# A change to a kernel

A Trainium2 kernel in raw Bass. Each change is traced through the code before it is run; then its result is given, and at the end why.

## The inputs

From the reference program:

~~~python
kernel_name = 'mk_recurrent_d1_jaxref_r8_d548a4'
~~~

The reference program's inputs, by name, type and shape:

~~~text
L0_attn_X: float32 [4, 1024, 128]
L0_attn_Wq: float32 [128, 1024]
L0_attn_Wk: float32 [128, 1024]
L0_attn_Wv: float32 [128, 1024]
L0_attn_Wpost: float32 [1024, 128]
L0_ffn_weight: float32 [128, 128]
L0_ffn_bias: float32 [128]
~~~

## The kernel

This version passes the check below. Parts that the changes do not touch are left out, as marked.

~~~python
from contextlib import ExitStack
import concourse.bass as bass
from concourse import mybir
def gated_attention_kernel(nc, x, wq, wk, wv, wpost, ffn_w, ffn_b, ident_in, neg_eye_in, out):
    F32, F32R = mybir.dt.float32, mybir.dt.float32r
    ALU, ACT, AX = mybir.AluOpType, mybir.ActivationFunctionType, mybir.AxisListType
    P = 128
    B, S, D = x.shape
    HD = wq.shape[1]
    DH = 64
    HP = HD // (2 * DH)
    NP = B * HP
    NT = B * S // P
    KT = S // P
    HALF = 512
    NS = 2 * NP
    QT = HALF // P
    NB = S // P
    QBK = 4
    SQ = 32
    LN_EPS, Q_EPS, Q_MAX, QB = 1e-5, 1e-30, 7.5, 32
    max_d = nc.dram_tensor("max_scratch", (2 * (HALF // P), P // SQ, SQ), F32, kind="Internal").ap()
    sum_d = nc.dram_tensor("sum_scratch", (2, P // SQ, SQ, HALF // SQ), F32, kind="Internal").ap()
    inv_d = nc.dram_tensor("inv_scratch", (2, HALF), F32, kind="Internal").ap()
    att_d = nc.dram_tensor("att_scratch", (NP, P, S), F32, kind="Internal").ap()
    x_t = x.rearrange("b (t p) d -> p (b t) d", p=P)
    out_t = out.rearrange("b (t p) d -> p (b t) d", p=P)
    def extras(s, r):
        n, half = s // 2, s % 2
        before, behind = [], []
# ... lines 31 to 51 left out
        return before, behind
    def among(s, r):
        n = s // 2
        if s == 0:
            return (("q", 1, 0), ("k", 1, 0), ("k", 1, 1), ("q", 1, 1))[r]
        if s % 2 == 0 and n + 1 < NP and r < 3:
            return (("k", n + 1, 0), ("k", n + 1, 1), ("q", n + 1, 1))[r]
        if s % 2 == 1 and n + 2 < NP and r == 3:
            return ("q", n + 2, 0)
    def fills(s, r):
        if s == 0:
            return [(1 + k // 8, k % 8) for k in range(3 * r, 3 * r + 3)]
        at = (s + 1, 2 * r + 4) if r < 2 else (s + 2, 2 * r - 4)
        return [(at[0], at[1] + i) for i in (0, 1)] if at[0] < NS else []
    FILLS = [("v", 0, 0), ("v", 0, 1), ("turn", 0)]
    for s in range(NS):
        for r in range(4):
            FILLS += [among(s, r)] if among(s, r) else []
            for part in extras(s, r):
                FILLS += part
    PROJECTED = [among(s, r) for s in range(NS) for r in range(4) if among(s, r)]
    number = {use: i for i, use in enumerate(FILLS)}
    fill_number = {use: i for i, use in enumerate(u for u in FILLS if u[0] != "quant")}
    BY_VECTOR = ((0, 2, 4, 6), (0,))
    def by_vector(s, j):
        return 0 < s < NS - 1 and j in BY_VECTOR[s % 2]
    def order(s):
        return [j ^ 1 if by_vector(s, j - j % 2) else j for j in range(KT)]
    def exps_until(s, j):
        return KT * s + order(s).index(j) + 1
    def subtractions_until(s, j):
        done = sum(by_vector(e, i) for e in range(s) for i in range(KT))
        return done + sum(by_vector(s, i) for i in range(j + 1))
    own = [slice(0, DH), slice(DH, P)]
    halves = (slice(0, HALF), slice(HALF, S))
    with ExitStack() as ctx:
        sb = lambda n, s, d=F32: ctx.enter_context(nc.sbuf_tensor(n, s, d))
        sem = lambda n: ctx.enter_context(nc.semaphore(n))
        w_v = sb("w_v", [P, HD])
        xT = sb("xTs", [P, S])
        with ExitStack() as rounded:
            sbr = lambda n, s: rounded.enter_context(nc.sbuf_tensor(n, s, F32R))
# ... lines 94 to 103 left out
        ones_r, minus_r = sb("ones_r", [P, P], F32R), sb("minus_r", [P, P], F32R)
# ... lines 105 to 107 left out
        with ExitStack() as early:
            first_rows = early.enter_context(nc.sbuf_tensor("first_rows", [P, HALF], F32R))
# ... lines 110 to 118 left out
        neg_eye = sb("neg_eye", [P, QT])
# ... lines 120 to 142 left out
        TC = HALF // P
        NC = NT // TC
        scores = [ctx.enter_context(nc.psum_tensor(f"scores{u}", [P, 2, HALF], F32)) for u in (0, 1)]
        acc = ctx.enter_context(nc.psum_tensor("acc", [P, HALF], F32))
        peaks = ctx.enter_context(nc.psum_tensor("peaks", [P, 2, HALF], F32))
        extra = ctx.enter_context(nc.psum_tensor("extra", [P, HALF], F32))
# ... lines 149 to 154 left out
        inverse_ready, refined, xn_ready = sem("inverse_ready"), sem("refined"), sem("xn_ready")
        block_maxima, block_scales, block_inverses = sem("block_maxima"), sem("block_scales"), sem("block_inverses")
        xT_ready = sem("xT_ready")
        blocks_step, unscaled, quant_step, w_quantised = sem("blocks_step"), sem("unscaled"), sem("quant_step"), sem("w_quantised")
        att_loaded = [sem(f"att_loaded{k}") for k in range(NP - HP)]
        x_loaded_back = [sem(f"x_loaded_back{c}") for c in range(NC)]
        wp_loaded, gated, gelu_done = sem("wp_loaded"), sem("gated"), sem("gelu_done")
        post_done, post_read, res_step, result_done, written = (sem(k) for k in ("post_done", "post_read", "res_step", "result_done", "written"))
        consts_set = sem("consts_set")
        first_filled = sem("first_filled")
        extra_filled, extra_read = sem("extra_filled"), sem("extra_read")
        peaks_filled, peaks_read = sem("peaks_filled"), sem("peaks_read")
        maxima_ready, maxima_turned = sem("maxima_ready"), sem("maxima_turned")
        max_stored, max_loaded, rep_loaded = sem("max_stored"), sem("max_loaded"), sem("rep_loaded")
        subtracted = sem("subtracted")
        group_summed = sem("group_summed")
        sums_stored, sums_loaded = sem("sums_stored"), sem("sums_loaded")
        combined, flat_inverted = sem("combined"), sem("flat_inverted")
        inv_stored, inv_loaded = sem("inv_stored"), sem("inv_loaded")
        highs_ready, lows_ready = sem("highs_ready"), sem("lows_ready")
        x_rounded, w_rounded, first_split = sem("x_rounded"), sem("w_rounded"), sem("first_split")
        x_split, half_projected = sem("x_split"), sem("half_projected")
        scores_ready, probs_ready, probs_summed = sem("scores_ready"), sem("probs_ready"), sem("probs_summed")
        pv_done, acc_read = sem("pv_done"), sem("acc_read")
        normalised = sem("normalised")
        stored = [sem(f"stored{k}") for k in range(HP)]
        block = ctx.enter_context(nc.Block())
        N_SET = 8
        N_WARM = 18
        first = {("x", 0, 0): scores[0][:, 0, :], ("q", 0, 0): acc[:, :], ("k", 0, 0): extra[:, :],
                 ("x", 0, 1): scores[0][:, 1, :], ("q", 0, 1): scores[1][:, 0, :], ("k", 0, 1): scores[1][:, 1, :]}
        FIRST = list(first)
        FIRST_PEAKS = (0, 2, 4, 6, 1, 3, 5, 7)
        parts = [(0, 0, NB // 2), (0, NB // 2, NB // 2)] + [(b, 0, NB) for b in range(1, B)]
        def part_of(b, k):
            return k if b == 0 else b + 1
        def high_number(use):
            name, n, half = use
            return 4 * n + 1 + ([("q", 0), ("k", 0), ("q", 1), ("k", 1)] if n == 0 else [("q", 0), ("k", 0), ("k", 1), ("q", 1)]).index((name, half))
        def above(eng, s, value):
            if value > 0:
                eng.wait_ge(s, value)
        def is_filled(eng, use):
            if use in first:
                eng.wait_ge(first_filled, FIRST.index(use) + 1)
            else:
                eng.wait_ge(extra_filled, fill_number[use] + 1)
        def bank(use):
            return first.get(use, extra[:, :])
        def is_read(eng, use):
            eng.wait_ge(extra_read, number[use] + 1)
        @block.sync
        def _(sp):
            def load_x(b):
                sp.dma_start(x_in[:, :, :], x[b].rearrange("(t p) d -> p t d", p=P)).then_inc(x_loaded, 16)
# ... lines 210 to 212 left out
            for w, src in ((w_q, wq), (w_k, wk), (w_v, wv)):
                sp.dma_start(w[:, 0:P], src[:, 0:P]).then_inc(w0_loaded, 16)
            sp.dma_start(ffn_in, ffn_w).then_inc(ffn_w_loaded, 16)
            sp.dma_start(ident[:, :], ident_in).then_inc(ident_loaded, 16)
            for w, src in ((w_q, wq), (w_k, wk), (w_v, wv)):
                sp.dma_start(w[:, P:HD], src[:, P:HD]).then_inc(w_loaded, 16)
            sp.dma_start(neg_eye[:, :], neg_eye_in).then_inc(consts_loaded, 16)
            sp.dma_start(bias[:, :], ffn_b.rearrange("(a d) -> a d", a=1).broadcast_to([P, D])).then_inc(consts_loaded, 16)
            def load_next_x(b):
                sp.wait_ge(xn_ready, 2 * b)
                load_x(b)
            def store_att(s):
                p, cols = s // 2, halves[s % 2]
                sp.wait_ge(normalised, s + 1)
                sp.dma_start(att_d[p, :, cols], att[p % HP][:, cols]).then_inc(stored[p % HP], 16)
            def load_att(p):
                sp.dma_start(home[p], att_d[p, :, :]).then_inc(att_loaded[p], 16)
            def load_x_back(c):
                sp.dma_start(x_back[c].rearrange("p (t d) -> p t d", d=D), x_t[:, c * TC:(c + 1) * TC, :]).then_inc(x_loaded_back[c], 16)
            def store_maxima(s):
                sp.wait_ge(maxima_turned, s)
                above(sp, max_loaded, 32 * (s - 1))
                above(sp, rep_loaded, 16 * (s - 1))
                for g in range(P // SQ):
                    sp.dma_start(max_d[:, g, :], turned[g * SQ:g * SQ + 2 * QT, :]).then_inc(max_stored, 16)
            def load_maxima(s):
                sp.wait_ge(max_stored, 16 * (P // SQ) * s)
                above(sp, scores_ready, KT * (s - 1))
                for h in (0, 1):
                    sp.dma_start(max_rows[s % 2][h * DH:h * DH + 1, :].bitcast(F32),
                                 max_d[h * QT:(h + 1) * QT, :, :].rearrange("(a t) g q -> a (t g q)", a=1)).then_inc(max_loaded, 16)
                if not any(by_vector(s, j) for j in range(KT)):
                    return
                above(sp, subtracted, subtractions_until(s - 2, KT - 1))
                sp.dma_start(max_rep[s % 2][:, :, :].rearrange("p h q -> p (h q)"),
                             max_d.rearrange("(a c) g q -> a (c g q)", a=1).broadcast_to([P, 2 * HALF])).then_inc(rep_loaded, 16)
            def store_sums(s):
                sp.wait_ge(group_summed, s + 1)
                above(sp, sums_loaded, 32 * s)
                sp.dma_start(sum_d.rearrange("h g i b -> (g i) h b"), group_sums[:, :].rearrange("p (h b) -> p h b", h=2)).then_inc(sums_stored, 16)
            def load_sums(s):
                sp.wait_ge(sums_stored, 16 * (s + 1))
                for h in (0, 1):
                    sp.dma_start(sums[own[h], :, :], sum_d[h].rearrange("g i b -> g (i b)").rearrange("g (r c) -> r g c", r=DH)).then_inc(sums_loaded, 16)
            def store_inverse(s):
                sp.wait_ge(flat_inverted, s + 1)
                above(sp, inv_loaded, 32 * s)
                sp.dma_start(inv_d.rearrange("h (r c) -> (h r) c", r=DH), sums_flat[:, :]).then_inc(inv_stored, 16)
            def spread_inverse(s):
                sp.wait_ge(inv_stored, 16 * (s + 1))
                above(sp, normalised, s - 1)
                for h in (0, 1):
                    sp.dma_start(inv[s % 2][own[h], :], inv_d[h:h + 1, :].broadcast_to([DH, HALF])).then_inc(inv_loaded, 16)
            load_next_x(1)
            for s in range(NS - 1):
# ... lines 268 to 329 left out
        def _(pe):
# ... lines 331 to 333 left out
            def fill(use):
                if use in first:
                    return first[use], first_filled
                above(pe, extra_read, number[use])
                return extra[:, :], extra_filled
            def has_xT(b, half):
                if b == 0:
                    pe.wait_ge(xT_ready, half + 1)
                else:
                    is_read(pe, ("x", b, 1))
# ... lines 344 to 353 left out
            def projected(use, h, i):
                name, n, half = use
                at = (n % HP) * P
                w_hi, w_lo = (wq_hi, wq_lo) if name == "q" else (wk_hi, wk_lo)
                left, right = ((w_hi, xT_hi), (w_hi, xT_lo), (w_lo, xT_hi))[i]
                return mm(extra[:, :], left[own[h], at:at + P], right[own[h], halves[half]],
                          start=(h == 0 and i == 0), stop=(h == 1 and i == 2), tile_position=row[h])
            def project_v(use, tiles=range(QT)):
                _, n, half = use
                at = (n % HP) * P
                w, filled = fill(use)
                pe.wait_ge(w_loaded if n > 0 else w0_loaded, 48)
                has_xT(n // HP, 1)
                for t in tiles:
                    for h in (0, 1):
                        tokens = half * HALF + t * P + h * DH
                        last = mm(w[own[h], t * P:(t + 1) * P], xT[:, tokens:tokens + DH], w_v[:, at:at + P],
                                  start=True, stop=True, tile_position=col[h])
                if tiles[-1] == QT - 1:
                    last.then_inc(filled, 1)
            def transpose_x(use):
                _, b, half = use
                w, filled = fill(use)
                pe.wait_ge(xn_ready, half + 1 if b == 0 else 2 * b + 2)
                for t in range(QT):
                    for h in (0, 1):
                        last = mm(w[own[h], t * P:(t + 1) * P], xn[b][:, half * QT + t, own[h]], ident[:, :],
                                  start=True, stop=True, tile_position=col[h])
                last.then_inc(filled, 1)
            def turn(use):
                w, filled = fill(use)
                pe.wait_ge(maxima_ready, use[1] + 1)
                for h in (0, 1):
                    last = mm(w[own[h], 0:P], maxes[:, h, :], ident[:, :], start=True, stop=True, tile_position=col[h])
                last.then_inc(filled, 1)
            def turn_square(use, src):
                w, filled = fill(use)
                if use[0] == "w":
# ... lines 392 to 397 left out
            def ffn(use):
                w, filled = fill(use)
                is_read(pe, ("turn_x", use[1]))
                for h in (0, 1):
                    last = mm(w[own[h], 0:D], quant_T[:, own[h]], ffn_wT[:, :], start=True, stop=True, tile_position=col[h])
                last.then_inc(filled, 1)
            def run(use):
                kind = use[0]
                if kind in ("q", "k"):
                    project(use)
                elif kind == "v":
                    project_v(use)
                elif kind == "x":
                    transpose_x(use)
                elif kind == "turn":
                    turn(use)
                elif kind == "turn_x":
                    turn_square(use, quant[use[1] % 2][:, :])
                elif kind == "quant":
                    pass
                elif kind == "w":
                    turn_square(use, ffn_wq)
                else:
                    ffn(use)
            def peak_ready(s, f):
                if f < 2 - s % 2:
                    pe.wait_ge(highs_ready, 4 * (s // 2) + 2 + f + 2 * (s % 2))
                above(pe, peaks_read, 8 * s + f)
            def peaked(s, f, h):
                z, t, keys = (s // 2) % 2, (s % 2) * QT + f // 2, halves[f % 2]
                return mm(peaks[:, h, :], q_hi[z][own[h], t * P:(t + 1) * P], k_hi[z][own[h], keys],
                          start=True, stop=True, tile_position=row[h])
            def peak(s, f):
                peak_ready(s, f)
                peaked(s, f, 0)
                peaked(s, f, 1).then_inc(peaks_filled, 1)
            def scored(s, j, h, i):
                z, qs, ks = (s // 2) % 2, halves[s % 2], slice(j * P, (j + 1) * P)
                w = scores[j % 2]
                if i < 3:
                    left, right = ((k_hi, q_hi), (k_hi, q_lo), (k_lo, q_hi))[i]
                    return mm(w[:, h, :], left[z][own[h], ks], right[z][own[h], qs], start=(i == 0),
                              stop=(i == 2 and by_vector(s, j)), tile_position=row[h])
                if s == 0 and j == 0:
                    is_read(pe, ("turn", 0))
                elif s > 0:
                    pe.wait_ge(max_loaded, 32 * s)
                sign, rows = (minus_r, max_rows[s % 2]) if s > 0 else (ones_r, first_rows)
                return mm(w[:, h, :], sign[own[h], :], rows[own[h], :], start=False, stop=True, tile_position=row[h])
            def score(s, j, use=None, at=None):
                if j == 0 and s == 0:
                    pe.wait_ge(peaks_read, 8)
                if j == 0 and s < 2:
                    pe.wait_ge(lows_ready, 4)
                elif j == 0:
                    is_read(pe, ("kq"[s % 2], s // 2, 1))
                last_s, last_j = (s, j - 2) if j > 1 else (s - 1, KT - 2 + j)
                if last_s >= 0 and by_vector(last_s, last_j):
                    pe.wait_ge(subtracted, subtractions_until(last_s, last_j))
                elif last_s >= 0:
                    pe.wait_ge(probs_ready, exps_until(last_s, last_j))
                if use is None:
                    for i in range(3 if by_vector(s, j) else 4):
                        for h in (0, 1):
                            last = scored(s, j, h, i)
                else:
                    above(pe, extra_read, number[use])
                    if use[1] // HP == 0:
                        pe.wait_ge(first_split, 3)
                    else:
                        pe.wait_ge(x_split, 2 * (use[1] // HP) - 1 + use[2])
                    for i in range(3):
                        first_half = projected(use, 0, i)
                        scored(s, j, 1, i)
                    first_half.then_inc(half_projected, 1)
                    scored(s, j, 0, 0)
                    scored(s, j, 1, 3)
                    scored(s, j, 0, 1)
                    peak_ready(*at)
                    peaked(*at, 1)
                    pe.wait_ge(half_projected, PROJECTED.index(use) + 1)
                    projected(use, 1, 0)
                    scored(s, j, 0, 2)
                    projected(use, 1, 1)
                    last = scored(s, j, 0, 3)
                    projected(use, 1, 2).then_inc(extra_filled, 1)
                    peaked(*at, 0).then_inc(peaks_filled, 1)
                last.then_inc(scores_ready, 1)
            def weigh(s, k):
                j = order(s)[k]
                if k == 0:
                    above(pe, acc_read, s)
                    is_read(pe, ("v", s // 2, 1))
                pe.wait_ge(probs_ready, 8 * s + k + 1)
                for h in (0, 1):
                    last = mm(acc[own[h], :], vals[(s // 2) % 2][:, j, own[h]], probs[j][:, h, :],
                              start=(k == 0), stop=(k == KT - 1), tile_position=col[h])
                last.then_inc(pv_done, 1)
            def first_peak(i):
                f = FIRST_PEAKS[i]
                keys = halves[f % 2]
                pe.wait_ge(highs_ready, 2 if f % 2 == 0 else 4)
                above(pe, peaks_read, i - 1)
                for h in (0, 1):
                    last = mm((peaks if i % 2 == 0 else scores[0])[:, h, :], q_hi[0][own[h], f // 2 * P:(f // 2 + 1) * P],
                              k_hi[0][own[h], keys], start=True, stop=True, tile_position=row[h])
                last.then_inc(peaks_filled, 1)
            pe.wait_ge(consts_set, N_SET)
            for _ in range(N_WARM):
                mm(peaks[:, 0, :], ones_r[:, :], max_rows[0][:, :], start=True, stop=True)
            pe.wait_ge(ident_loaded, 16)
            transpose_x(("x", 0, 0))
            project(("q", 0, 0))
            project(("k", 0, 0))
            transpose_x(("x", 0, 1))
            first_peak(0)
            pe.wait_ge(xT_ready, 2)
            first_peak(1)
            project(("q", 0, 1))
            first_peak(2)
            project(("k", 0, 1))
            pe.wait_ge(lows_ready, 2)
            for i in range(3, 7):
                first_peak(i)
                project_v(("v", 0, 0), range(i - 3, i - 2))
            project_v(("v", 0, 1), range(0, 1))
            first_peak(7)
            project_v(("v", 0, 1), range(1, QT))
            turn(("turn", 0))
            for s in range(NS):
                for r in range(4):
                    before, behind = extras(s, r)
                    todo = fills(s, r)
                    for at in todo[:1]:
                        peak(*at)
                    score(s, 2 * r)
                    score(s, 2 * r + 1, among(s, r), todo[1] if among(s, r) else None)
                    for at in todo[1:2] if among(s, r) is None else ():
                        peak(*at)
                    for use in before:
                        run(use)
                    if r > 0:
                        weigh(s, 2 * r - 2)
                        weigh(s, 2 * r - 1)
                    elif s > 0:
                        weigh(s - 1, 6)
                        weigh(s - 1, 7)
                    for at in todo[2:3]:
                        peak(*at)
                    for use in behind:
                        run(use)
                    for at in todo[3:]:
                        peak(*at)
            weigh(NS - 1, 6)
            weigh(NS - 1, 7)
            def post(p, half):
                b, h = p // HP, p % HP
                for t in range(TC):
                    for i in (0, 1):
                        tokens = half * HALF + t * P + i * DH
                        last = mm(scores[b % 2][own[i], half, t * D:(t + 1) * D], home[p][:, tokens:tokens + DH], wp[:, h, :],
                                  start=(h == 0 and t == 0), stop=(h == HP - 1 and t == TC - 1), tile_position=col[i])
                if h == HP - 1:
                    last.then_inc(post_done, 1)
# ... lines 562 to 574 left out
        def _(act):
            sa = nc.scalar
            def negate_means(p):
                b, t0, nt = parts[p]
                act.wait_ge(summed, p + 1)
                sa.activation(stats[:, 5, b, t0:t0 + nt], stats[:, 0, b, t0:t0 + nt], ACT.Copy, scale=-1.0 / D).then_inc(means_ready, 1)
            def centre(b, part):
                act.wait_ge(means_ready, part_of(b, 0) + 1)
                for t in range(4 * part, 4 * part + 4):
                    last = sa.activation(x_in[:, t, :], x_in[:, t, :], ACT.Identity, bias=stats[:, 5, b, t:t + 1])
                if part == 1:
                    last.then_inc(centred, 1)
            def square(p):
                b, t0, nt = parts[p]
                act.wait_ge(centred, p + 1)
                sa.activation(xn[b][:, t0:t0 + nt, :], x_in[:, t0:t0 + nt, :], ACT.Square).then_inc(squared, 1)
            def root(p):
                b, t0, nt = parts[p]
                act.wait_ge(var_summed, p + 1)
                var = stats[:, 1, b, t0:t0 + nt]
                sa.activation(var, var, ACT.Identity, scale=1.0 / D, bias=eps[:, :]).then_inc(var_ready, 1)
                act.wait_ge(var_ready, p + 1)
                sa.activation(stats[:, 2, b, t0:t0 + nt], var, ACT.Sqrt).then_inc(root_ready, 1)
            def scale_rows(b, part):
                act.wait_ge(refined, 4 * part_of(b, 0) + 4)
                for t in range(4 * part, 4 * part + 4):
                    last = sa.activation(xn[b][:, t, :], x_in[:, t, :], ACT.Copy, scale=stats[:, 3, b, t:t + 1])
                last.then_inc(xn_ready, 1)
            def unscale(t):
                act.wait_ge(block_inverses, t // NB + 1)
                act.wait_ge(extra_read, number["quant", t])
                for c in range(QBK):
                    last = sa.activation(extra[:, 2 * P + c * QB:2 * P + (c + 1) * QB], xn[t // NB][:, t % NB, c * QB:(c + 1) * QB],
                                         ACT.Copy, scale=blk_inv[:, t, c:c + 1])
                last.then_inc(unscaled, 1)
            def gates(b):
                for t in range(b * NB, (b + 1) * NB):
                    is_read(act, ("ffn", t))
                sa.activation(gate[:, b * NB:(b + 1) * NB, :], gate[:, b * NB:(b + 1) * NB, :], ACT.Silu).then_inc(gated, 1)
            def gelu(p):
                if p < NP - HP:
                    act.wait_ge(att_loaded[p], 16)
                else:
                    act.wait_ge(normalised, 2 * p + 2)
                sa.activation(home[p], home[p], ACT.Gelu).then_inc(gelu_done, 1)
            def copy_xT(use):
                _, b, half = use
                is_filled(act, use)
                sa.copy(xT[:, halves[half]], bank(use)).then_inc(xT_ready, 1)
            def copy_xT_later(use):
                _, b, half = use
                is_filled(act, use)
                sa.copy(xT[:, halves[half]], bank(use)).then_inc(extra_read, 1)
            def round_xT(use):
                _, b, half = use
                is_read(act, use)
                sa.copy(xT_hi[:, halves[half]], xT[:, halves[half]]).then_inc(x_rounded, 1)
            def high(use):
                name, n, half = use
                is_filled(act, use)
                dst = (q_hi if name == "q" else k_hi)[n % 2]
                sa.copy(dst[:, halves[half]], bank(use)).then_inc(highs_ready, 1)
            def copy_v(use):
                _, n, half = use
                is_filled(act, use)
                sa.copy(vals[n % 2][:, half * QT:(half + 1) * QT, :].rearrange("p t e -> p (t e)"), bank(use)).then_inc(extra_read, 1)
            def copy_square(use, dst):
                is_filled(act, use)
                sa.copy(dst[:, :], extra[:, 0:P]).then_inc(extra_read, 1)
            def copy_acc(s):
                act.wait_ge(pv_done, 8 * s + 8)
                above(act, normalised, s - 1)
                sa.copy(raw[s % 2][:, :], acc[:, :]).then_inc(acc_read, 1)
            def exps(s, k):
                j = order(s)[k]
# ... lines 650 to 652 left out
                else:
                    act.wait_ge(scores_ready, 8 * s + j + 1)
                    src = scores[j % 2]
                    if s > 0:
                        before = order(s - 1).index(j)
                        act.wait_ge(pv_done, 8 * (s - 1) + before + 1)
                        act.wait_ge(probs_summed, 7 * (s - 1) + max(1, before))
                sa.activation(probs[j][:, :, :], src[:, :, :], ACT.Exp, scale=DH ** -0.5).then_inc(probs_ready, 1)
            act.wait_ge(consts_set, N_SET)
            sa.activation(spare[:, :], eps[:, :], ACT.Sqrt)
# ... lines 663 to 742 left out
        def _(pool):
            gp = nc.gpsimd
            gp.memset(ones_r[:, :].bitcast(F32), 1.0).then_inc(consts_set, 1)
            gp.memset(minus_r[:, :].bitcast(F32), -1.0).then_inc(consts_set, 1)
            for z in (0, 1):
                gp.memset(max_rows[z][:, :].bitcast(F32), 0.0).then_inc(consts_set, 1)
            gp.memset(maxes[:, :, :], 0.0).then_inc(consts_set, 1)
            gp.memset(maxima[:, :].bitcast(F32), 0.0).then_inc(consts_set, 1)
            gp.memset(exponent[:, :].bitcast(mybir.dt.int32), 0x7F800000).then_inc(consts_set, 1)
            gp.memset(eps[:, :], LN_EPS).then_inc(consts_set, 1)
            def normalise(s):
                pool.wait_ge(inv_loaded, 32 * (s + 1))
                pool.wait_ge(acc_read, s + 1)
                p = s // 2
                above(pool, stored[p % HP], 32 * (p // HP))
                by_32 = lambda a: a.rearrange("p (b i) -> p b i", i=SQ)
                gp.tensor_tensor(by_32(att[p % HP][:, halves[s % 2]]), by_32(raw[s % 2][:, :]),
                                 inv[s % 2][:, :].rearrange("p (i b) -> p b i", i=SQ), ALU.mult).then_inc(normalised, 1)
            def refine(p):
                b, t0, nt = parts[p]
                var, r, t = (stats[:, k, b, t0:t0 + nt] for k in (1, 3, 4))
                pool.wait_ge(inverse_ready, p + 1)
                gp.tensor_tensor(t, r, r, ALU.mult).then_inc(refined, 1)
                pool.wait_ge(refined, 4 * p + 1)
                gp.tensor_tensor(t, t, var, ALU.mult).then_inc(refined, 1)
                pool.wait_ge(refined, 4 * p + 2)
                gp.tensor_scalar(t, t, -0.5, 1.5, ALU.mult, ALU.add).then_inc(refined, 1)
                pool.wait_ge(refined, 4 * p + 3)
                gp.tensor_tensor(r, r, t, ALU.mult).then_inc(refined, 1)
            def floor_blocks(b):
                blocks = blk_max[:, b * NB:(b + 1) * NB, :]
                pool.wait_ge(block_maxima, b + 1)
                gp.tensor_scalar(blocks, blocks, 1.0 / Q_MAX, Q_EPS, ALU.mult, ALU.max).then_inc(block_scales, 1)
            refine(0)
            refine(1)
# ... lines 778 to 782 left out
            for s in range(NS):
                later = s // 2 // HP + 1
                for j in range(1, KT):
# ... lines 786 to 797 left out
                    before = probs[order(s)[0]] if j == 1 else prob_sum[s % 2]
                    gp.tensor_tensor(prob_sum[s % 2][:, :, :], before[:, :, :], probs[order(s)[j]][:, :, :], ALU.add).then_inc(probs_summed, 1)
                    if j == ((7, 5)[s % 2] if s < NS - 2 else 3) and s > 1:
                        normalise(s - 2)
            normalise(NS - 2)
            normalise(NS - 1)
        @block.vector
        def _(dve):
            v = nc.vector
            FOLD_AT = (3, 3)
            def sum_rows(p):
                b, t0, nt = parts[p]
                if b == 0:
                    dve.wait_ge(x0_loaded[p], 16)
                else:
                    dve.wait_ge(x_loaded, 16 * b)
                v.tensor_reduce(stats[:, 0, b, t0:t0 + nt], x_in[:, t0:t0 + nt, :], AX.X, ALU.add).then_inc(summed, 1)
            def sum_squares(p):
                b, t0, nt = parts[p]
                dve.wait_ge(squared, p + 1)
                v.tensor_reduce(stats[:, 1, b, t0:t0 + nt], xn[b][:, t0:t0 + nt, :], AX.X, ALU.add).then_inc(var_summed, 1)
            def invert_root(p):
                b, t0, nt = parts[p]
                dve.wait_ge(root_ready, p + 1)
                v.reciprocal(stats[:, 3, b, t0:t0 + nt], stats[:, 2, b, t0:t0 + nt]).then_inc(inverse_ready, 1)
            def centre_first(p):
                _, t0, nt = parts[p]
                rows = x_in[:, t0:t0 + nt, :]
                dve.wait_ge(means_ready, p + 1)
                v.tensor_tensor(rows, rows, stats[:, 5, 0, t0:t0 + nt].unsqueeze(2).broadcast_to([P, nt, D]), ALU.add).then_inc(centred, 1)
            def scale_first(p):
                _, t0, nt = parts[p]
                dve.wait_ge(refined, 4 * p + 4)
                v.tensor_tensor(xn[0][:, t0:t0 + nt, :], x_in[:, t0:t0 + nt, :],
                                stats[:, 3, 0, t0:t0 + nt].unsqueeze(2).broadcast_to([P, nt, D]), ALU.mult).then_inc(xn_ready, 1)
            def block_max(b):
                dve.wait_ge(xn_ready, 2 * b + 2)
                v.tensor_reduce(blk_max[:, b * NB:(b + 1) * NB, :].rearrange("p t c -> p (t c)"),
                                xn[b][:, :, :].rearrange("p t (c q) -> p (t c) q", q=QB), AX.X, ALU.max,
                                apply_absolute_value=True).then_inc(block_maxima, 1)
            def block_inverse(b):
                ts = slice(b * NB, (b + 1) * NB)
                dve.wait_ge(block_scales, b + 1)
                v.reciprocal(blk_inv[:, ts, :], blk_max[:, ts, :]).then_inc(block_inverses, 1)
            n_blocks = [0]
            def block_step(ins):
                n_blocks[0] += 1
                ins.then_inc(blocks_step, 1)
                dve.wait_ge(blocks_step, n_blocks[0])
            def blocks_w():
                dve.wait_ge(ffn_w_loaded, 16)
                block_step(v.tensor_reduce(blk_max[:, NT, :], ffn_in.rearrange("p (c q) -> p c q", q=QB), AX.X, ALU.max,
                                           apply_absolute_value=True))
                block_step(v.tensor_scalar(blk_max[:, NT, :], blk_max[:, NT, :], 1.0 / Q_MAX, Q_EPS, ALU.mult, ALU.max))
                block_step(v.reciprocal(blk_inv[:, NT, :], blk_max[:, NT, :]))
            def quantise(before, part, src, dst, q, g, tile, done_sem):
                blocked = lambda a: a.rearrange("p (c q) -> p c q", q=QB)
                spread = lambda a: a[:, tile, :].unsqueeze(2).broadcast_to([P, QBK, QB])
                word = lambda a: a.bitcast(mybir.dt.int32)
                done = [before + (0, 3, 5, 8)[part] + (part > 0 and src is not None)]
                def step(ins):
                    ins.then_inc(quant_step, 1)
                    done[0] = done[0] + 1
                    dve.wait_ge(quant_step, done[0])
                h, f = (t[:, :] for t in tmp)
                BIG = 1.5 * 2.0 ** 24
                if part == 0:
                    if src is not None:
                        step(v.tensor_tensor(blocked(q), blocked(src), spread(blk_inv), ALU.mult))
                    step(v.tensor_tensor(word(g), word(q), word(exponent[:, :]).broadcast_to([P, D]), ALU.bitwise_and))
                    step(v.tensor_scalar(h, g, 1.0, 0.0625, ALU.max, ALU.mult))
                    step(v.scalar_tensor_tensor(g, h, BIG, q, ALU.mult, ALU.add))
                elif part == 1:
                    step(v.scalar_tensor_tensor(f, h, -BIG, g, ALU.mult, ALU.add))
                    step(v.tensor_tensor(q, q, f, ALU.subtract))
                elif part == 2:
                    step(v.tensor_tensor(q, q, h, ALU.add))
                    step(v.scalar_tensor_tensor(q, q, 0.0, h, ALU.is_le, ALU.mult))
                    step(v.scalar_tensor_tensor(g, q, -2.0, f, ALU.mult, ALU.add))
                else:
                    v.tensor_tensor(blocked(dst), blocked(g), spread(blk_max), ALU.mult).then_inc(done_sem, 1)
            def quantise_tile(t, part):
                if part == 0:
                    dve.wait_ge(unscaled, t + 1)
                quantise(9 + 8 * t, part, None, quant[t % 2][:, :], extra[:, 2 * P:3 * P], extra[:, 3 * P:4 * P],
                         t, extra_read)
            def gate_argument(t):
                is_filled(dve, ("ffn", t))
                v.tensor_tensor(gate[:, t, :], extra[:, 0:D], bias[:, :], ALU.add).then_inc(extra_read, 1)
            def low(use):
                name, n, half = use
                z, cols = n % 2, halves[half]
                dve.wait_ge(highs_ready, high_number(use))
                hi, lo = (q_hi, q_lo) if name == "q" else (k_hi, k_lo)
                v.tensor_tensor(lo[z][:, cols], bank(use), hi[z][:, cols], ALU.subtract
                                ).then_inc(lows_ready if use in first else extra_read, 1)
            def low_x(use):
                _, b, half = use
                dve.wait_ge(x_rounded, 2 * b + half + 1)
                v.tensor_tensor(xT_lo[:, halves[half]], xT[:, halves[half]], xT_hi[:, halves[half]], ALU.subtract).then_inc(x_split, 1)
            def reduce_peaks(s, f):
                dve.wait_ge(peaks_filled, 8 * s + f + 1)
                if f == 0:
                    dve.wait_ge(maxima_ready, s)
                v.tensor_reduce(half_maxes[:, :, f // 2, f % 2], peaks[:, :, :], AX.X, ALU.max).then_inc(peaks_read, 1)
            def join_maxima(s):
                dve.wait_ge(peaks_read, 8 * s + 8)
                joined = maxes[:, :, 0:QT] if s == 0 else maxima[:, 0:2 * QT].rearrange("p (h t) -> p h t", h=2)
                v.tensor_reduce(joined, half_maxes[:, :, :, :], AX.X, ALU.max).then_inc(maxima_ready, 1)
            def turn_squares(s):
                dve.wait_ge(maxima_ready, s + 1)
                above(dve, max_stored, 16 * (s - 1))
                v.transpose(turned[:, :], maxima[:, :].bitcast(F32)).then_inc(maxima_turned, 1)
            def spread_first_rows():
                is_filled(dve, ("turn", 0))
                v.tensor_tensor(first_rows[:, :].rearrange("r (k p) -> r k p", k=QT),
                                extra[:, 0:P].unsqueeze(1).broadcast_to([P, QT, P]),
                                neg_eye[:, :].unsqueeze(2).broadcast_to([P, QT, P]), ALU.mult).then_inc(extra_read, 1)
            def first_reduce(i):
                f = FIRST_PEAKS[i]
                dve.wait_ge(peaks_filled, i + 1)
                v.tensor_reduce(half_maxes[:, :, f // 2, f % 2], (peaks if i % 2 == 0 else scores[0])[:, :, :], AX.X, ALU.max
                                ).then_inc(peaks_read, 1)
            def subtract_maxima(s, j):
                if not any(by_vector(s, i) for i in range(j)):
                    dve.wait_ge(rep_loaded, 16 * s)
                dve.wait_ge(scores_ready, 8 * s + j + 1)
                before = order(s - 1).index(j)
                dve.wait_ge(pv_done, 8 * (s - 1) + before + 1)
                dve.wait_ge(probs_summed, 7 * (s - 1) + max(1, before))
                v.tensor_tensor(probs[j][:, :, :], scores[j % 2][:, :, :], max_rep[s % 2][:, :, :], ALU.subtract).then_inc(subtracted, 1)
            def fold_sums(s):
                dve.wait_ge(probs_summed, 7 * s + 7)
                above(dve, sums_stored, 16 * s)
                v.tensor_reduce(group_sums[:, :], prob_sum[s % 2][:, :, :].rearrange("p h (b i) -> p (h b) i", i=SQ), AX.X, ALU.add,
                                apply_transpose=True).then_inc(group_summed, 1)
            def invert_sums(s):
                dve.wait_ge(sums_loaded, 32 * (s + 1))
                above(dve, inv_stored, 16 * s)
                v.tensor_reduce(sums_flat[:, :], sums[:, :, :].rearrange("p g c -> p c g"), AX.X, ALU.add).then_inc(combined, 1)
                dve.wait_ge(combined, s + 1)
                v.reciprocal(sums_flat[:, :], sums_flat[:, :]).then_inc(flat_inverted, 1)
            for p in (0, 1):
                sum_rows(p)
            for p in (0, 1):
                centre_first(p)
            def quantise_w(part):
                quantise(0, part, ffn_in, ffn_wq, ffn_wT[:, :], quant_T[:, :], NT, w_quantised)
            dve.wait_ge(consts_set, N_SET)
# ... lines 947 to 949 left out
            sum_squares(1)
            scale_first(0)
            invert_root(1)
            quantise_w(0)
            scale_first(1)
            for part in range(1, 4):
                quantise_w(part)
            low(("q", 0, 0))
            low(("k", 0, 0))
            for i in range(4):
                first_reduce(i)
            low(("q", 0, 1))
            low(("k", 0, 1))
            for i in range(4, 8):
                first_reduce(i)
            join_maxima(0)
            dve.wait_ge(consts_loaded, 32)
            spread_first_rows()
            for s in range(NS):
                n, half = s // 2, s % 2
                ahead, later = n + 1 < NP, n // HP + 1
                for r in range(4):
                    todo = fills(s, r)
                    if half == 1 and r == 3:
                        quantise_tile(n, 3)
                    for at in todo[:1]:
                        reduce_peaks(*at)
                    if by_vector(s, 2 * r):
                        subtract_maxima(s, 2 * r)
                    if half == 1 and r == 1 and n > 0:
                        gate_argument(n - 1)
                    if half == 1 and r == 2:
                        quantise_tile(n, 1)
                    for at in todo[1:2]:
                        reduce_peaks(*at)
                    if r == (1 if s > 0 else 2) and s + 1 < NS:
                        join_maxima(s + 1)
                    if r == 1 and s > 1 and (half == 1 or False or s == NS - 2):
                        invert_sums(s - 2)
                    turns_x = n % HP == HP - 2 and later < B
                    if r == FOLD_AT[half] and half == 1 and s < NS - 1 and not turns_x:
                        fold_sums(s - 1)
                    if half == 0 and among(s, r):
                        low(among(s, r))
                    if n + 2 < NP and half == 1 and r == 3:
                        low(("q", n + 2, 0))
                    if r == (1 if s > 0 else 2) and s + 1 < NS:
                        turn_squares(s + 1)
                    if r == 0 and half == 0 and s > 1 and not False and s < NS - 2:
                        invert_sums(s - 2)
                    for at in todo[2:]:
                        reduce_peaks(*at)
                    if half == 0 and r == 0 and n % HP == HP - 1 and later < B:
                        low_x(("x", later, 1))
                    if half == 1 and r in (1, 2):
                        quantise_tile(n, 2 * r - 2)
                    if half == 1 and r == 2 and turns_x:
                        low_x(("x", later, 0))
                    if not (half == 1 and s < NS - 1 and not turns_x) and r == (FOLD_AT[half] if s < NS - 1 else 1) and s > 0:
                        fold_sums(s - 1)
                    if r == 3 and s == NS - 1:
                        invert_sums(NS - 2)
                    if s == 0 and r == 3:
                        block_max(0)
                    if s == 1 and r == 0:
                        block_inverse(0)
                    if later < B:
                        if half == 0 and r == 3 and n % HP == 2:
# ... lines 1018 to 1026 left out
            def result(c):
# ... lines 1028 to 1030 left out
                dve.wait_ge(post_done, c + 1)
                v.tensor_tensor(rows, as_rows(scores[b % 2][:, half, :]), rows, ALU.add).then_inc(post_read, 1)
                dve.wait_ge(post_read, c + 1)
                dve.wait_ge(gated, b + 1)
                v.tensor_tensor(rows, rows, gate[:, c * TC:(c + 1) * TC, :], ALU.mult).then_inc(res_step, 1)
                dve.wait_ge(res_step, c + 1)
                dve.wait_ge(x_loaded_back[c], 16)
                v.tensor_tensor(rows, rows, as_rows(x_back[c]), ALU.add).then_inc(result_done, 1)
            gate_argument(NP - 1)
            fold_sums(NS - 1)
# ... lines 1041 to 1045 left out
_INS = ["L0_attn_X", "L0_attn_Wq", "L0_attn_Wk", "L0_attn_Wv", "L0_attn_Wpost", "L0_ffn_weight", "L0_ffn_bias"]
def kernel(**inputs):
# ... lines 1048 to 1052 left out
    def add(name, a):
        arrays[name] = a
        args.append(nc.dram_tensor(name, a.shape, mybir.dt.from_np(a.dtype), kind="ExternalInput").ap())
# ... lines 1056 to 1058 left out
    add("neg_identity", -np.tile(np.eye(64, 4, dtype=np.float32), (2, 1)))
    out = nc.dram_tensor("out_dram", inputs["L0_attn_X"].shape, mybir.dt.float32, kind="ExternalOutput").ap()
# ... lines 1061 to 1064 left out
~~~

## The check

Each version is built for the chip and then run in the instruction-level simulator with its race detector on. The run must end, and the outputs must be finite and agree with the reference within bounds. A version can fail by a data race, a semaphore race, a deadlock, NaN or inf, wrong values, a read of memory that it has not written, or a refusal by the build. The simulator fills memory that was never written with NaN and refuses most reads of bytes that still belong to an earlier tile.

## Change 1, to the kernel above

~~~diff
--- before.py
+++ after.py
@@ -63,7 +63,7 @@
             return [(1 + k // 8, k % 8) for k in range(3 * r, 3 * r + 3)]
         at = (s + 1, 2 * r + 4) if r < 2 else (s + 2, 2 * r - 4)
         return [(at[0], at[1] + i) for i in (0, 1)] if at[0] < NS else []
-    FILLS = [("v", 0, 0), ("v", 0, 1), ("turn", 0)]
+    FILLS = [("v", 0, 0), ("v", 0, 1)]
     for s in range(NS):
         for r in range(4):
             FILLS += [among(s, r)] if among(s, r) else []
@@ -74,7 +74,7 @@
     fill_number = {use: i for i, use in enumerate(u for u in FILLS if u[0] != "quant")}
     BY_VECTOR = ((0, 2, 4, 6), (0,))
     def by_vector(s, j):
-        return 0 < s < NS - 1 and j in BY_VECTOR[s % 2]
+        return s > 0 and j in BY_VECTOR[s % 2 if s < NS - 1 else 0]
     def order(s):
         return [j ^ 1 if by_vector(s, j - j % 2) else j for j in range(KT)]
     def exps_until(s, j):
@@ -161,7 +161,7 @@
         wp_loaded, gated, gelu_done = sem("wp_loaded"), sem("gated"), sem("gelu_done")
         post_done, post_read, res_step, result_done, written = (sem(k) for k in ("post_done", "post_read", "res_step", "result_done", "written"))
         consts_set = sem("consts_set")
-        first_filled = sem("first_filled")
+        first_filled, rows_spread = sem("first_filled"), sem("rows_spread")
         extra_filled, extra_read = sem("extra_filled"), sem("extra_read")
         peaks_filled, peaks_read = sem("peaks_filled"), sem("peaks_read")
         maxima_ready, maxima_turned = sem("maxima_ready"), sem("maxima_turned")
@@ -182,7 +182,8 @@
         N_SET = 8
         N_WARM = 18
         first = {("x", 0, 0): scores[0][:, 0, :], ("q", 0, 0): acc[:, :], ("k", 0, 0): extra[:, :],
-                 ("x", 0, 1): scores[0][:, 1, :], ("q", 0, 1): scores[1][:, 0, :], ("k", 0, 1): scores[1][:, 1, :]}
+                 ("x", 0, 1): scores[0][:, 1, :], ("q", 0, 1): scores[1][:, 0, :], ("k", 0, 1): scores[1][:, 1, :],
+                 ("turn", 0): acc[:, :]}
         FIRST = list(first)
         FIRST_PEAKS = (0, 2, 4, 6, 1, 3, 5, 7)
         parts = [(0, 0, NB // 2), (0, NB // 2, NB // 2)] + [(b, 0, NB) for b in range(1, B)]
@@ -439,7 +440,7 @@
                     return mm(w[:, h, :], left[z][own[h], ks], right[z][own[h], qs], start=(i == 0),
                               stop=(i == 2 and by_vector(s, j)), tile_position=row[h])
                 if s == 0 and j == 0:
-                    is_read(pe, ("turn", 0))
+                    pe.wait_ge(rows_spread, 1)
                 elif s > 0:
                     pe.wait_ge(max_loaded, 32 * s)
                 sign, rows = (minus_r, max_rows[s % 2]) if s > 0 else (ones_r, first_rows)
@@ -447,9 +448,9 @@
             def score(s, j, use=None, at=None):
                 if j == 0 and s == 0:
                     pe.wait_ge(peaks_read, 8)
-                if j == 0 and s < 2:
-                    pe.wait_ge(lows_ready, 4)
-                elif j == 0:
+                if s == 0 and j < 2:
+                    pe.wait_ge(lows_ready, 2 + 2 * j)
+                elif j == 0 and s > 1:
                     is_read(pe, ("kq"[s % 2], s // 2, 1))
                 last_s, last_j = (s, j - 2) if j > 1 else (s - 1, KT - 2 + j)
                 if last_s >= 0 and by_vector(last_s, last_j):
@@ -502,6 +503,9 @@
                     last = mm((peaks if i % 2 == 0 else scores[0])[:, h, :], q_hi[0][own[h], f // 2 * P:(f // 2 + 1) * P],
                               k_hi[0][own[h], keys], start=True, stop=True, tile_position=row[h])
                 last.then_inc(peaks_filled, 1)
+            def warm():
+                for _ in range(2):
+                    mm(acc[:, :], ones_r[:, :], max_rows[0][:, :], start=True, stop=True)
             pe.wait_ge(consts_set, N_SET)
             for _ in range(N_WARM):
                 mm(peaks[:, 0, :], ones_r[:, :], max_rows[0][:, :], start=True, stop=True)
@@ -520,9 +524,9 @@
             for i in range(3, 7):
                 first_peak(i)
                 project_v(("v", 0, 0), range(i - 3, i - 2))
-            project_v(("v", 0, 1), range(0, 1))
+                warm()
             first_peak(7)
-            project_v(("v", 0, 1), range(1, QT))
+            project_v(("v", 0, 1))
             turn(("turn", 0))
             for s in range(NS):
                 for r in range(4):
@@ -531,7 +535,9 @@
                     for at in todo[:1]:
                         peak(*at)
                     score(s, 2 * r)
-                    score(s, 2 * r + 1, among(s, r), todo[1] if among(s, r) else None)
+                    if s == 0:
+                        peak(*todo[1])
+                    score(s, 2 * r + 1, among(s, r), todo[2 if s == 0 else 1] if among(s, r) else None)
                     for at in todo[1:2] if among(s, r) is None else ():
                         peak(*at)
                     for use in before:
@@ -542,12 +548,8 @@
                     elif s > 0:
                         weigh(s - 1, 6)
                         weigh(s - 1, 7)
-                    for at in todo[2:3]:
-                        peak(*at)
                     for use in behind:
                         run(use)
-                    for at in todo[3:]:
-                        peak(*at)
             weigh(NS - 1, 6)
             weigh(NS - 1, 7)
             def post(p, half):
@@ -804,7 +806,6 @@
         @block.vector
         def _(dve):
             v = nc.vector
-            FOLD_AT = (3, 3)
             def sum_rows(p):
                 b, t0, nt = parts[p]
                 if b == 0:
@@ -854,7 +855,7 @@
                 blocked = lambda a: a.rearrange("p (c q) -> p c q", q=QB)
                 spread = lambda a: a[:, tile, :].unsqueeze(2).broadcast_to([P, QBK, QB])
                 word = lambda a: a.bitcast(mybir.dt.int32)
-                done = [before + (0, 3, 5, 8)[part] + (part > 0 and src is not None)]
+                done = [before + (0, 3, 6, 8)[part] + (part > 0 and src is not None)]
                 def step(ins):
                     ins.then_inc(quant_step, 1)
                     done[0] = done[0] + 1
@@ -870,8 +871,8 @@
                 elif part == 1:
                     step(v.scalar_tensor_tensor(f, h, -BIG, g, ALU.mult, ALU.add))
                     step(v.tensor_tensor(q, q, f, ALU.subtract))
+                    step(v.tensor_tensor(q, q, h, ALU.add))
                 elif part == 2:
-                    step(v.tensor_tensor(q, q, h, ALU.add))
                     step(v.scalar_tensor_tensor(q, q, 0.0, h, ALU.is_le, ALU.mult))
                     step(v.scalar_tensor_tensor(g, q, -2.0, f, ALU.mult, ALU.add))
                 else:
@@ -911,8 +912,8 @@
             def spread_first_rows():
                 is_filled(dve, ("turn", 0))
                 v.tensor_tensor(first_rows[:, :].rearrange("r (k p) -> r k p", k=QT),
-                                extra[:, 0:P].unsqueeze(1).broadcast_to([P, QT, P]),
-                                neg_eye[:, :].unsqueeze(2).broadcast_to([P, QT, P]), ALU.mult).then_inc(extra_read, 1)
+                                acc[:, 0:P].unsqueeze(1).broadcast_to([P, QT, P]),
+                                neg_eye[:, :].unsqueeze(2).broadcast_to([P, QT, P]), ALU.mult).then_inc(rows_spread, 1)
             def first_reduce(i):
                 f = FIRST_PEAKS[i]
                 dve.wait_ge(peaks_filled, i + 1)
@@ -956,15 +957,13 @@
                 quantise_w(part)
             low(("q", 0, 0))
             low(("k", 0, 0))
-            for i in range(4):
-                first_reduce(i)
-            low(("q", 0, 1))
-            low(("k", 0, 1))
-            for i in range(4, 8):
+            for i in range(8):
                 first_reduce(i)
             join_maxima(0)
+            low(("q", 0, 1))
             dve.wait_ge(consts_loaded, 32)
             spread_first_rows()
+            low(("k", 0, 1))
             for s in range(NS):
                 n, half = s // 2, s % 2
                 ahead, later = n + 1 < NP, n // HP + 1
@@ -980,15 +979,15 @@
                         gate_argument(n - 1)
                     if half == 1 and r == 2:
                         quantise_tile(n, 1)
-                    for at in todo[1:2]:
+                    if half == 1 and r == 3 and s < NS - 1:
+                        fold_sums(s - 1)
+                    for at in todo[1:]:
                         reduce_peaks(*at)
                     if r == (1 if s > 0 else 2) and s + 1 < NS:
                         join_maxima(s + 1)
                     if r == 1 and s > 1 and (half == 1 or False or s == NS - 2):
                         invert_sums(s - 2)
                     turns_x = n % HP == HP - 2 and later < B
-                    if r == FOLD_AT[half] and half == 1 and s < NS - 1 and not turns_x:
-                        fold_sums(s - 1)
                     if half == 0 and among(s, r):
                         low(among(s, r))
                     if n + 2 < NP and half == 1 and r == 3:
@@ -997,15 +996,13 @@
                         turn_squares(s + 1)
                     if r == 0 and half == 0 and s > 1 and not False and s < NS - 2:
                         invert_sums(s - 2)
-                    for at in todo[2:]:
-                        reduce_peaks(*at)
                     if half == 0 and r == 0 and n % HP == HP - 1 and later < B:
                         low_x(("x", later, 1))
                     if half == 1 and r in (1, 2):
                         quantise_tile(n, 2 * r - 2)
                     if half == 1 and r == 2 and turns_x:
                         low_x(("x", later, 0))
-                    if not (half == 1 and s < NS - 1 and not turns_x) and r == (FOLD_AT[half] if s < NS - 1 else 1) and s > 0:
+                    if s > 0 and half == 0 and r == 3 or s == NS - 1 and r == 1:
                         fold_sums(s - 1)
                     if r == 3 and s == NS - 1:
                         invert_sums(NS - 2)
~~~

### Trace

1. The diff, hunk by hunk.
- `FILLS` loses `("turn", 0)`: `number` and `fill_number` shift; `extra_filled`, `extra_read`.
- `by_vector`: step NS-1 now uses (0, 2, 4, 6); `order`, `subtracted`, `rep_loaded`, `max_rep`.
- New semaphore `rows_spread`.
- `first` gains `("turn", 0): acc`; `first_filled` reaches 7.
- `scored` waits on `rows_spread`.
- `score`: `lows_ready` 2 for (0,0), 4 for (0,1), none for s=1.
- `warm()`: two matmuls into `acc`.
- Prologue: `warm()` in the loop, `project_v(("v", 0, 1))` whole after `first_peak(7)`.
- s=0: peak order todo[0], todo[1], then todo[2] inside `score`; trailing peaks removed.
- `FOLD_AT` removed.
- `quantise`: offsets (0, 3, 6, 8), one step moves to part 1.
- `spread_first_rows` reads `acc`, increments `rows_spread`.
- VectorE prologue: `low(("q", 0, 1))` and `low(("k", 0, 1))` move behind `join_maxima(0)`.
- VectorE loop: `fold_sums` and `reduce_peaks` move.

2. Counts on `extra`. Removing the turn drops one `extra_filled` and one `extra_read` increment, and both dictionaries renumber. ("q",1,0) now has number 2: `above(pe, extra_read, 2)` is met by the two `copy_v` calls. `turn` takes `first_filled`, seventh in TensorE order, and `is_filled(dve, ("turn", 0))` waits for index 6 + 1 = 7. The counts agree.

3. `warm()` into `acc`. The earlier tenant is ("q",0,0), read by `high` on ScalarE and `low` on VectorE. Is it read before the first warm matmul? `pe.wait_ge(lows_ready, 2)` stands before the loop; VectorE's first two increments are `low(("q",0,0))` and `low(("k",0,0))`, each waiting on `highs_ready`. Operands `ones_r` and `max_rows[0]` are memset under `consts_set`; output is [128, 512] fp32, one bank. `load_maxima(2)` rewrites `max_rows[0]` only after `scores_ready` 8. Closed by those waits.

4. The turn in `acc`. `turn` writes `acc[own[h], 0:P]` with `start=True` after the warm matmuls; the Trainium skill, "PSUM — Partial Sum Buffer", states that matmuls start and complete in program order. `spread_first_rows` reads `acc[:, 0:128]`, both halves written. The next writer is `weigh(0, 0)`, behind `scored(0, 0, h, 3)` with `pe.wait_ge(rows_spread, 1)`, so the read has finished. One PSUM input on VectorE is legal.

5. `lows_ready` for `score(0, 0)`. It reads `q_lo[0]` and `k_lo[0]` in columns 0:512, covered by 2, and writes `scores[0]`, covered by `peaks_read` 8. `score(0, 1)` overwrites `scores[1]`, the banks of ("q",0,1) and ("k",0,1), and waits for 4, which only the two moved `low` calls give. `score(1, 0)` follows it on the same queue. Closed.

6. Prologue deadlock? VectorE runs `first_reduce(0..7)`, needing `peaks_filled` 1..8. `first_peak(3..6)` need `peaks_read` i-1 and `highs_ready` 4, which ScalarE gives after `first_filled`. None waits on the moved lows. `project_v(("v",0,1))` waits `extra_read` 1 from `copy_v(("v",0,0))`, filled at i=6. `turn` waits `maxima_ready` 1 from `join_maxima(0)`; then come `low` q, spread, `low` k. TensorE's `peak(1, 0)` needs `peaks_read` 8 only. ScalarE's order, lines 663 to 742, is left out. No cycle in the printed lines.

7. Peaks at s=0. r=0: todo = (1,0), (1,1), (1,2). TensorE: `peak(1,0)`, `score(0,0)`, `peak(1,1)` waiting `peaks_read` 9, `score(0,1)` with `peak_ready(1,2)` waiting 10. VectorE reduces (1,0), (1,1), (1,2) in order before `low(("q",1,0))`; the `extra_filled` increment comes in the same `score`. r=1: `score(0,3)` waits `extra_read` 3, given by that `low`, which precedes the r=1 reductions. r=2: todo = (1,6), (1,7), (2,0). `reduce_peaks(2,0)` now precedes `join_maxima(1)` on VectorE, and contains `if f == 0: dve.wait_ge(maxima_ready, s)` with s=2.

8. Who raises `maxima_ready` to 2? Only `join_maxima` increments it. `join_maxima(0)` gives 1. The second increment is `join_maxima(1)`, under `if r == (1 if s > 0 else 2) and s + 1 < NS`, so at s=0, r=2. In the passing code the order was `todo[1:2]` = (1,7), `join_maxima(1)`, then `todo[2:]` = (2,0). Now `for at in todo[1:]` runs (1,7), then (2,0), then `join_maxima(1)`. `fills(0, 2)` covers k = 6, 7, 8, and k=8 gives (1 + 1, 0) = (2,0). VectorE's queue is strict FIFO by the same skill page, so it waits for `maxima_ready >= 2` with the value at 1, and the instruction that would increment it stands behind the wait. Both lines are printed, and `sem("maxima_ready")` has no other printed producer. The wait is never met on any schedule.

9. Is (2,0) reached? `peak_ready(2, 0)` waits `highs_ready` 4·1 + 2 = 6, that is `high(("k",1,0))`, projected in `score(0,3)` at r=1, and `peaks_read` 16, given by (1,7). TensorE fills it inside `score(0,5)`, `peaks_filled` becomes 17, and VectorE passes its first wait and stops at the second. TensorE then stops at `peak(2,1)`, waiting `peaks_read` 17; `store_maxima(1)` waits on `maxima_turned` for ever.

10. Any fault before that point? In `score(0, 2r+1)` the peak moves from todo[1] to todo[2]; `peak_ready` still guards `peaks` by `peaks_read`. At r=1, (1,3), (1,4), (1,5) need 11, 12, 13, each supplied by the previous reduction. `half_projected` waits are unchanged. Nothing earlier is unordered in the printed lines.

11. `quantise`. With `src` set, `quantise_w` steps: part 0 gives 4, part 1 starts at 3+1 = 4 and ends at 7, part 2 starts at 6+1 = 7 and ends at 9, matching base `9 + 8 * t`. For tiles: 3, then 6, then 8. Consistent. Part 1 runs at r=2 before part 2, as `quantise_tile(n, 1)` precedes `quantise_tile(n, 2 * r - 2)`.

12. `by_vector` at NS-1 and `fold_sums`. `load_maxima(NS-1)` now loads `max_rep`, so `rep_loaded` reaches 16(NS-1), as `subtract_maxima` expects; its place in the SP loop and the vector branch of `exps` are left out. Every s > 0 still folds s-1 once: odd s at r=3, even s at r=3, NS-1 at r=1. These lie after the stop in step 8.

13. Weighing. The moves of the turn, the warm matmuls and the lows are each closed by a printed wait. The merged `todo[1:]` loop puts `reduce_peaks(2, 0)` ahead of `join_maxima(1)` at s=0, r=2, a self-wait on VectorE that is certain and comes early. The run is expected to hang there.

Verdict before the run: it deadlocks (chance of passing: 2 in 100).

### Result

The version deadlocked.

~~~text
DeadlockException: Deadlock detected!
simulate(): machine quiescent with 43 timeline(s) still parked — deadlock:
  core 0 I-13079: parked on SemWait { wait: SyncWait { sync_type: semaphore, id: 193, ant_name: Some("scores_ready"), wait_mode: sem_ge_imm, wait_value: Some(7), wait_reg: None }, receive_overhead_ns: 8 }
  core 0 I-15849: parked on SemWait { wait: SyncWait { sync_type: semaphore, id: 194, ant_name: Some("probs_ready"), wait_mode: sem_ge_imm, wait_value: Some(7), wait_reg: None }, receive_overhead_ns: 8 }
  core 0 I-17549: parked on SemWait { wait: SyncWait { sync_type: semaphore, id: 173, ant_name: Some("maxima_ready"), wait_mode: sem_ge_imm, wait_value: Some(2), wait_reg: None }, receive_overhead_ns: 7 }
[cut]
~~~

## Trying a fix

Step 8 found this fault: the parked wait on `maxima_ready` for 2 is `reduce_peaks(2, 0)`, queued ahead of `join_maxima(1)` by `for at in todo[1:]`. The parked `scores_ready` 7 is the missing `score(0, 6)`, behind the `peak(2, 1)` of step 9. The message is cut.

~~~diff
--- before.py
+++ after.py
@@ -982,8 +982,10 @@
                     if half == 1 and r == 3 and s < NS - 1:
                         fold_sums(s - 1)
-                    for at in todo[1:]:
+                    for at in todo[1:2]:
                         reduce_peaks(*at)
                     if r == (1 if s > 0 else 2) and s + 1 < NS:
                         join_maxima(s + 1)
+                    for at in todo[2:]:
+                        reduce_peaks(*at)
                     if r == 1 and s > 1 and (half == 1 or False or s == NS - 2):
                         invert_sums(s - 2)
~~~

`join_maxima(1)` needs `peaks_read` 16, which (1,7) supplies, and raises `maxima_ready` to 2 before `reduce_peaks(2, 0)` waits. Later steps have only two fills per round, so nothing else moves. No count changes, and `todo[2]` is still reduced before the `low` of that round. The remaining risk lies in what the deadlock hid: the vector path at step NS-1 and the earlier `fold_sums`, both resting partly on left-out lines. It looks moderate. Chance of passing: 85 in 100.

The patched version passed the check.

The pass confirms that the deadlock is gone and that it hid no fault the check finds; the patched version was not run on a chip. The patch cures the fault: `join_maxima(s + 1)` again stands between `todo[1:2]` and `todo[2:]`. It gives up only the merging of those two loops. By the printed lines the `todo[2:]` loop would also do lower down, after the join. The other hunks were run only together.

## Why change 1 failed

An engine that runs its instructions in order can never meet a wait whose only increment stands behind that wait in its own queue. The printed lines give the rule its case: `reduce_peaks(s, 0)` waits for `maxima_ready` s, and only `join_maxima` raises it. Before the change, running `todo[2:]` after the join protected these lines. A chip would hang too (not run), since VectorE's queue is strict FIFO.

The trace in hindsight. Step 8 decided it, with the right cause; the message confirms the wait for 2.

Step 6 has two false details, neither affecting the outcome. "`first_peak(3..6)` need `peaks_read` i-1 and `highs_ready` 4": i=3 has f=6, which is even, so it waits for 2. "needs `peaks_read` 8 only": `peak_ready(1, 0)` also waits for `highs_ready` 4.

Step 7's "`extra_read` 3" rested on the left-out `extras`, and the printed part of the message shows no wait on `peaks_read` for step 9's stop at `peak(2,1)`, which rests on `extras` as well: a fill listed there could stop TensorE sooner. The run reaching s=0, r=2 settles step 6's doubt about ScalarE's order up to there. The patched version keeps the `by_vector` change and passes, which settles step 12's left-out lines for the simulator only.

To carry over. When two loops on one engine's stream are merged or moved, list each wait inside the moved calls and check that its incrementing instruction, if issued by the same engine, still comes earlier. Run the irregular trip by hand, here s=0, where `fills` returns three entries and at r=2 the third, (2,0), belongs to step 2 while the other two belong to step 1.
